# A change to a kernel

A Trainium2 kernel in raw Bass. Each change is traced through the code before it is run; then its result is given, and at the end why.

## The inputs

From the reference program:

~~~python
kernel_name = 'mk_seq_preln_d2_jaxref_r8_10a7f3'
~~~

The reference program's inputs, by name, type and shape:

~~~text
L0_attn_x: float32 [4, 512, 256]
L0_attn_Wq: float32 [256, 256]
L0_attn_Wk: float32 [256, 256]
L0_attn_Wv: float32 [256, 256]
L0_attn_Wo: float32 [256, 256]
L0_ffn_W_up: float32 [1024, 256]
L0_ffn_W_gate: float32 [1024, 256]
L0_ffn_W_down: float32 [256, 1024]
L1_attn_w_qkv: float32 [768, 256]
L1_attn_b_qkv: float32 [768]
L1_attn_w_out: float32 [256, 256]
L1_attn_b_out: float32 [256]
L1_ffn_gate_w: float32 [16, 256]
L1_ffn_gate_b: float32 [16]
L1_ffn_w1_shared: float32 [256, 176]
L1_ffn_w2_shared: float32 [176, 256]
L1_ffn_w3_shared: float32 [256, 176]
L1_ffn_w1_routed: float32 [16, 256, 176]
L1_ffn_w2_routed: float32 [16, 176, 256]
L1_ffn_w3_routed: float32 [16, 256, 176]
~~~

## The kernel

This version passes the check below. Parts that the changes do not touch are left out, as marked.

~~~python
from contextlib import ExitStack
import concourse.bass as bass
from concourse import mybir
ALU = mybir.AluOpType
ACT = mybir.ActivationFunctionType
F32 = mybir.dt.float32
F32R = mybir.dt.float32r
BF16 = mybir.dt.bfloat16
X = mybir.AxisListType.X
P = 128
D = 256
KH = D // P
B, T = 4, 512
TJ = T // P
NTOK = B * T
NH, HD = 16, 16
NP = NH // 2
HS = 64
Q_LO, K_LO, AUX = 16, 32, 48
FF = 1024
FM = FF // P
NE, EH = 16, 176
HID = NE * EH
TOP_K = 4
PAIR = 2 * P
NPAIRS = 1 + HID // PAIR
GROUP = 16
NEG = -1.0e30
EPS = 1e-5
TEPS = 1e-8
LOGIT_PAD = 20
XT_Z, XT_LN1, XT_LN2, XT_CTX, XT_LN3 = range(5)
NXT = 5
XT_BANK = {XT_Z: 2, XT_LN1: 0, XT_LN2: 0, XT_CTX: 0, XT_LN3: 4}
XT0_BANK = 2
WO_BANK = (4, 5, 0, 1)
HALF = T // 2
ROUTER_PARTS = 7
ROUTER_PAIR = 1
LN0_AGGR = 4
LAG = 2
T_BANK, PO_BANK = 6, 7
LOGIT_BANK = PO_BANK
TURN_AT = ((0, 0), (1, 1), (2, 1), (3, 1))
def attention_order():
    order = []
    for s in range(-1, NP + LAG + 1):
# ... lines 48 to 52 left out
        for u in range(TJ):
            for place in range(3):
                for kind, p, at in turns:
                    if at == (u, place) and (kind == "turn_out" or 0 <= p < NP):
                        order.append((kind, p, 0))
                if place == 0 and 0 <= s < NP:
# ... lines 59 to 66 left out
ORDER = attention_order()
UNITS = [x for x in ORDER if x[0] in ("score", "scoreT")]
TURNS = [x for x in ORDER if x[0].startswith("turn")]
TURN_READS = {"turn_k": 2, "turn_q": 1, "turn_shifted_q": 1, "turn_out": 1}
N_TURN_READS = sum(TURN_READS[k] for k, _, _ in TURNS)
TERNARY_AT = ((4, 0), (5, 3), (7, 3))
ABS_AT = (("scoreT", 0, 0), ("scoreT", 1, 0), ("scoreT", 3, 0))
NORM3_AT = ORDER[0]
LOGITS_AT = ("score", 0, 1)
Z_AT = ("value", NP - 1, TJ - 2)
assert NORM3_AT[0] == "turn_k"
def turn_reads(event):
    n = TURNS.index(event)
    return sum(TURN_READS[k] for k, _, _ in TURNS[: n + 1])
def unit_slot(unit):
    return UNITS.index(unit) % 3
def load_expert_step(sp, wstage, u, slot, w1, w3, w2, done):
    ats = [w1[:, bass.ts(u, PAIR)], w3[:, bass.ts(u, PAIR)], w2[bass.ts(u, PAIR), :]]
    for k in range(3):
        sp.dma_start(wstage[:, slot, k], ats[k].rearrange("(c p) n -> p c n", p=P)).then_inc(done, 16)
def layers(nc, x, wqkv0, wo0, w_up, w_gate, w_down, wqkv1, bqk1, bv1, wo1, bo1, gate_w, gate_b,
           w1, w3, w2, x3_d, routing_d, stage, below, absout, xt4, big, wstage, kept):
    with ExitStack() as ctx:
        def sb(name, shape, dt=F32):
            return ctx.enter_context(nc.sbuf_tensor(name, shape, dt))
        def sem(name):
            return ctx.enter_context(nc.semaphore(name))
        ps = ctx.enter_context(nc.psum_tensor("ps", [P, 8, 512], F32))
# ... lines 95 to 162 left out
        def by_tokens(bank):
            return ps[:, bank].rearrange("p (k t) -> p k t", k=KH)
# ... lines 165 to 238 left out
        N_CONSTS = 12
        N_ROUTE = 8 + 2 * TJ
        block = ctx.enter_context(nc.Block())
        loads = [wqkv0, wo0, wqkv1, wo1, gate_w, w_up, w_gate, w_down]
        UP, DOWN = 5, 7
        def staged(n):
            rows, cols = loads[n].shape
            c = rows // P
            return stage[:, n % 2, 0:c * cols].rearrange("p (c n) -> p c n", c=c)
        def loaded(eng, n):
            eng.wait_ge(w_loaded[n % 2], 16 * (n // 2 + 1))
        @block.sync
        def _(sp):
            def load_weights(n):
                sp.dma_start(staged(n), loads[n].rearrange("(c p) n -> p c n", p=P)).then_inc(
                    w_loaded[n % 2], 16)
            sp.dma_start(xin[:], x[0:T, :].rearrange("(j p) n -> p j n", p=P)).then_inc(x_loaded, 16)
            load_weights(0)
            load_weights(1)
            sp.dma_start(bqk[:], bqk1).then_inc(bias_loaded, 16)
            sp.dma_start(bv[:], bv1).then_inc(bias_loaded, 16)
            sp.dma_start(bo[:], bo1.to_broadcast([P, D])).then_inc(bias_loaded, 16)
            sp.dma_start(gb[:], gate_b.to_broadcast([P, NE])).then_inc(bias_loaded, 16)
            sp.wait_ge(qkv0_split, 2)
            load_weights(2)
            for n in range(3, len(loads)):
                sp.wait_ge(split_end, n - 2)
                load_weights(n)
            def batch(b, more):
                x3_rows = x3_d[bass.ts(b, T), :].rearrange("(j p) n -> p j n", p=P)
                if more:
                    x_rows = x[bass.ts(b + 1, T), :].rearrange("(j p) n -> p j n", p=P)
                    sp.wait_ge(x1_ready, b * TJ + TJ)
                    sp.dma_start(xin[:], x_rows).then_inc(x_loaded, 16)
                sp.wait_ge(x3_ready, b * TJ + TJ)
                sp.dma_start(x3_rows, xres[:]).then_inc(x3_stored, 16)
            with sp.Fori(0, B - 1) as b:
                batch(b, True)
            batch(B - 1, False)
            sp.wait_ge(xt_psum, (B - 1) * 2 * NXT + 2 * XT_CTX + 2)
            load_expert_step(sp, wstage, 0, 0, w1, w3, w2, first_loaded)
            load_expert_step(sp, wstage, 1, 1, w1, w3, w2, first_loaded)
            sp.wait_ge(first_loaded, 96)
            sp.wait_ge(x3_stored, 16 * B)
        @block.gpsimd
        def _(pool):
            def rstd_of(count, k):
                for g in range(2):
                    tiles = slice(2 * g, 2 * g + 2)
                    pool.wait_ge(aggr_done[k], TJ * count - 2 + 2 * g)
                    pool.tensor_tensor(vareps[:, k, tiles], mv[:, k, tiles, 1], epsc[:, tiles], ALU.add)\
                        .then_inc(vareps_done[k], 1)
                    pool.wait_ge(vareps_done[k], 2 * count - 1 + g)
                    pool.tensor_tensor(rstd[:, k, tiles], vareps[:, k, tiles], halfc[:, tiles], ALU.pow)\
                        .then_inc(rstd_done[k], 1)
# ... lines 294 to 318 left out
            def prepare_weights():
# ... lines 320 to 325 left out
                for k in range(3):
                    pool.wait_ge(abs_summed, k + 1)
                    pool.partition_all_reduce(abstot[:, k:k + 1], abssum[:, k:k + 1], P,
                                              bass.bass_isa.ReduceOp.add).then_inc(scale_step, 1)
                    pool.wait_ge(scale_step, 4 * k + 1)
                    pool.tensor_scalar(tscale[:, k:k + 1], abstot[:, k:k + 1], 1.0 / (FF * D), TEPS,
                                       ALU.mult, ALU.add).then_inc(scale_step, 1)
                    pool.wait_ge(scale_step, 4 * k + 2)
                    pool.tensor_scalar(thalf[:, k:k + 1], tscale[:, k:k + 1], 0.5, 0.0,
                                       ALU.mult, ALU.add).then_inc(scale_step, 1)
                    pool.tensor_scalar(tnhalf[:, k:k + 1], tscale[:, k:k + 1], -0.5, 0.0,
                                       ALU.mult, ALU.add).then_inc(scale_step, 1)
                    pool.wait_ge(scale_step, 4 * k + 4)
                    if k == 2:
# ... lines 340 to 343 left out
            def pads():
                pool.memset(qkt[:, :, 0:NH, AUX:HS].bitcast(F32), 0.0).then_inc(pads_ready, 1)
                pool.memset(qkt[:, :, NH:2 * NH, AUX:AUX + 2].bitcast(F32), 1.0).then_inc(pads_ready, 1)
                pool.memset(qkt[:, :, NH:2 * NH, AUX + 2:HS].bitcast(F32), 0.0).then_inc(pads_ready, 1)
            def rest(b, more):
# ... lines 349 to 358 left out
                pool.tensor_tensor(xres[:], xres[:], bo[:].rearrange("p (a n) -> p a n", a=1).to_broadcast([P, TJ, D]),
                                   ALU.add).then_inc(bias_added, 1)
                if more:
                    pool.wait_ge(xt_psum, b * 2 * NXT + 2 * XT_CTX + 2)
                    pool.tensor_tensor(pfence[:], epsc[:, 0:1], epsc[:, 0:1], ALU.add)
                    pads()
                rstd_of(b * 3 + 3, 1)
# ... lines 366 to 372 left out
        def _(dve):
            def statistics(k, j, src):
                dve.bn_stats(stats[:, k, j], src[:, j]).then_inc(stats_done[k], 1)
            def aggregate(count, k, tiles):
                dve.wait_ge(stats_done[k], TJ * count - TJ + tiles[-1] + 1)
                dve.memset(fence[:], 0.0)
                for j in tiles:
                    dve.bn_aggr(mv[:, k, j], stats[:, k, j]).then_inc(aggr_done[k], 1)
            def normalised(count, k, src):
                for j in range(TJ):
                    if j % 2 == 0:
                        dve.wait_ge(rstd_done[k], 2 * count - 1 + j // 2)
                    dve.tensor_scalar(xn[:, j], src[:, j], mv[:, k, j, 0:1], rstd[:, k, j:j + 1],
                                      ALU.subtract, ALU.mult).then_inc(xn_ready[k], 1)
            def tile_statistics(b, n, j, ready):
                dve.wait_ge(ready, b * TJ + j + 1)
                statistics(1, j, xres)
                if j % 2:
                    aggregate(b * 3 + n, 1, (j - 1, j))
            def low_half(b, t, kh, bias=None):
                bank = ps[:, XT_BANK[t] + kh]
                dve.wait_ge(xt_hi, b * 2 * NXT + 2 * t + kh + 1)
                if bias is None:
                    dve.tensor_tensor(xt[:, 1, kh], bank, xt[:, 0, kh].bitcast(F32), ALU.subtract)\
                        .then_inc(xt_lo, 1)
                else:
                    dve.scalar_tensor_tensor(xt[:, 1, kh], bank, bias, xt[:, 0, kh].bitcast(F32),
                                             ALU.add, ALU.subtract).then_inc(xt_lo, 1)
            def low_tokens(b, t, g):
                at = slice(HALF * g, HALF * (g + 1))
                dve.wait_ge(xt_hi, b * 2 * NXT + 2 * t + g + 1)
                dve.tensor_tensor(xt[:, 1, :, at], by_tokens(XT_BANK[t] + g), xt[:, 0, :, at].bitcast(F32),
                                  ALU.subtract).then_inc(xt_lo, 1)
            def low_halves0(b):
                for g in range(2):
                    at = slice(HALF * g, HALF * (g + 1))
                    dve.wait_ge(xt0_hi, b * 2 + g + 1)
                    dve.tensor_tensor(xt0[:, 1, :, at], by_tokens(XT0_BANK + g),
                                      xt0[:, 0, :, at].bitcast(F32), ALU.subtract).then_inc(xt0_lo, 1)
            def low_heads(b, j):
                dve.wait_ge(qk_hi, b * 8 + 2 * j + 2)
                bank = ps[:, 2 * (j % 2)].rearrange("p (h c) -> p h c", h=2 * NH)
                dve.tensor_tensor(qkt[:, j, 0:NH, Q_LO:Q_LO + HD], bank[:, 0:NH],
                                  qkt[:, j, 0:NH, 0:HD].bitcast(F32), ALU.subtract).then_inc(qk_lo, 1)
                dve.tensor_tensor(qkt[:, j, NH:2 * NH, K_LO:K_LO + HD], bank[:, NH:2 * NH],
                                  qkt[:, j, NH:2 * NH, 0:HD].bitcast(F32), ALU.subtract).then_inc(qk_lo, 1)
            def attention(b, first):
                for event in ORDER:
                    kind, p, u = event
                    if kind == "turn_k":
# ... lines 423 to 425 left out
                        dve.tensor_copy(kb[P // 2:P, p % 4], ps[P // 2:P, T_BANK]).then_inc(turn_read, 1)
                        if event == NORM3_AT and not first:
                            low_norm3(b - 1)
                    elif kind == "score":
# ... lines 430 to 434 left out
                        if u == TJ - 1:
# ... lines 436 to 439 left out
                            dve.tensor_tensor(qkt[:, :, 2 * p:2 * p + 2, AUX + 1], negm[:, p % 2],
                                              aux.bitcast(F32), ALU.subtract).then_inc(m_ready, 1)
                        if first and (p, u) in TERNARY_AT:
                            k = TERNARY_AT.index((p, u))
                            w = (tup, tgate, tdown)[k]
                            dve.wait_ge(below_done, k + 1)
                            dve.scalar_tensor_tensor(w[:, :, :].rearrange("p c n -> p (c n)"), stage[:, (UP + k) % 2],
                                                     thalf[:, k:k + 1], below[:, k % 2], ALU.is_gt, ALU.subtract)\
                                .then_inc(split_end, 1)
                        if not first and p >= ROUTER_PAIR and TJ * (p - ROUTER_PAIR) + u < ROUTER_PARTS:
                            router(b - 1, TJ * (p - ROUTER_PAIR) + u)
                    elif kind == "turn_out":
# ... lines 452 to 462 left out
                low_half(b, XT_Z, 1)
                if not first:
                    dve.wait_ge(x3_stored, b * 16)
                for j in range(TJ):
                    dve.wait_ge(attn_psum, b * TJ + j + 1)
                    dve.tensor_tensor(xres[:, j], ps[:, WO_BANK[j], 0:D], xin[:, j], ALU.add).then_inc(x1_ready, 1)
                    if j:
                        tile_statistics(b, 1, j - 1, x1_ready)
            def feed_forward(b, more):
# ... lines 472 to 486 left out
                for j in range(TJ):
# ... lines 488 to 490 left out
                    dve.scalar_tensor_tensor(xres[:, j], ps[:, 4 + j, 0:D], tsgd[:, 0:1], xres[:, j],
                                             ALU.mult, ALU.add).then_inc(x2_ready, 1)
                    if j:
                        tile_statistics(b, 2, j - 1, x2_ready)
            def second_attention(b):
                for m in range(4):
                    dve.wait_ge(qk1_hi, b * 4 + m + 1)
                    dve.scalar_tensor_tensor(qk1[:, 1, m], ps[:, m], bqk[:, m:m + 1], qk1[:, 0, m].bitcast(F32),
                                             ALU.add, ALU.subtract).then_inc(qk1_lo, 1)
                for j in range(TJ):
                    dve.wait_ge(v1_hi, b * TJ + j + 1)
                    dve.tensor_tensor(v1[:, 1, j], ps[:, 4 + j, 0:D], v1[:, 0, j].bitcast(F32), ALU.subtract)\
                        .then_inc(v1_lo, 1)
                def maximum(j):
                    dve.wait_ge(s1_psum, b * TJ + j + 1)
                    dve.tensor_reduce(nm1[:, j:j + 1], ps[:, j], X, ALU.max, negate=True).then_inc(nm1_part, 1)
                    dve.wait_ge(nm1_part, b * TJ + j + 1)
                    dve.tensor_scalar(nm1s[:, j:j + 1], nm1[:, j:j + 1], 1.0 / 16, None, ALU.mult)\
                        .then_inc(nm1_ready, 1)
                def normalise(j):
                    dve.wait_ge(exp1_done, b * TJ + j + 1)
                    dve.reciprocal(ri1[:, j:j + 1], rs1[:, j:j + 1]).then_inc(ri1_done, 1)
                    dve.wait_ge(ri1_done, b * TJ + j + 1)
                    dve.tensor_scalar(p1[:, j], p1[:, j], ri1[:, j:j + 1], None, ALU.mult).then_inc(p1_ready, 1)
# ... lines 515 to 525 left out
                for j in range(TJ):
                    dve.wait_ge(out1_psum, b * TJ + j + 1)
                    if j == 0:
                        dve.wait_ge(bias_added, b + 1)
                    dve.tensor_tensor(xres[:, j], ps[:, 4 + j, 0:D], xres[:, j], ALU.add).then_inc(x3_ready, 1)
                    if j:
                        tile_statistics(b, 3, j - 1, x3_ready)
            def low_norm3(b):
                for g in range(2):
                    low_tokens(b, XT_LN3, g)
            def router(b, part):
                at = b * N_ROUTE
                s = score[:, :, 0:NE]
                if part == 0:
                    dve.wait_ge(elog_done, b + 1)
                    dve.tensor_scalar(prob[:], elog[:], 1.0, None, ALU.add).then_inc(route, 1)
                    dve.wait_ge(route, at + 1)
                    dve.reciprocal(elog[:], prob[:]).then_inc(route, 1)
                elif part == 1:
                    dve.wait_ge(route, at + 2)
                    dve.tensor_tensor(s, elog[:], gb[:].rearrange("p (a e) -> p a e", a=1).to_broadcast(
                        [P, TJ, NE]), ALU.add).then_inc(route, 1)
                elif part == 2:
                    dve.wait_ge(route, at + 3)
                    dve.memset(fence[:], 0.0)
                    for j in range(TJ):
                        dve.max(top8[:, j], score[:, j]).then_inc(route, 1)
                elif part == 3:
                    dve.wait_ge(route, at + 3 + TJ)
                    dve.tensor_reduce(topsum[:], top8[:, :, 0:TOP_K], X, ALU.add).then_inc(route, 1)
                    dve.tensor_copy(top4[:, :, 0:TOP_K], top8[:, :, 0:TOP_K]).then_inc(route, 1)
                elif part == 4:
                    dve.wait_ge(route, at + 5 + TJ)
                    dve.reciprocal(topinv[:], topsum[:]).then_inc(route, 1)
                    for j in range(TJ):
                        dve.match_replace(others[:, j], top4[:, j], score[:, j], -3.0e38).then_inc(route, 1)
                elif part == 5:
                    dve.wait_ge(route, at + 6 + 2 * TJ)
                    dve.tensor_tensor(prob[:], others[:, :, 0:NE], s, ALU.not_equal).then_inc(route, 1)
                    dve.wait_ge(route, at + 7 + 2 * TJ)
                    dve.tensor_tensor(prob[:], prob[:], s, ALU.mult).then_inc(route, 1)
                else:
                    dve.wait_ge(route, at + 8 + 2 * TJ)
                    dve.tensor_tensor(probs[:], prob[:], topinv[:].rearrange(
                        "p (j a) -> p j a", a=1).to_broadcast([P, TJ, NE]), ALU.mult).then_inc(probs_ready, 1)
# ... lines 571 to 612 left out
        def _(act):
            def high_half(b, t, kh, bias=None):
                bank = ps[:, XT_BANK[t] + kh]
                act.wait_ge(xt_psum, b * 2 * NXT + 2 * t + kh + 1)
                if bias is None:
                    act.activation(xt[:, 0, kh], bank, ACT.Copy).then_inc(xt_hi, 1)
                else:
                    act.activation(xt[:, 0, kh], bank, ACT.Identity, bias=bias).then_inc(xt_hi, 1)
            def high_tokens(b, t, g):
                at = slice(HALF * g, HALF * (g + 1))
                act.wait_ge(xt_psum, b * 2 * NXT + 2 * t + g + 1)
                act.activation(xt[:, 0, :, at], by_tokens(XT_BANK[t] + g), ACT.Copy).then_inc(xt_hi, 1)
            def high_halves0(b):
                for g in range(2):
                    at = slice(HALF * g, HALF * (g + 1))
                    act.wait_ge(xt0_psum, b * 2 + g + 1)
                    act.activation(xt0[:, 0, :, at], by_tokens(XT0_BANK + g), ACT.Copy).then_inc(xt0_hi, 1)
            def high_heads(b):
                for j in range(TJ):
                    act.wait_ge(qkv_psum, b * TJ + j + 1)
                    bank = ps[:, 2 * (j % 2)].rearrange("p (h a c) -> p h a c", h=2 * NH, a=1)
                    act.activation(qkt[:, j, 0:NH, 0:AUX].rearrange("p h (a c) -> p h a c", c=HD)[:, :, 0:3:2],
                                   bank[:, 0:NH].to_broadcast([P, NH, 2, HD]), ACT.Copy).then_inc(qk_hi, 1)
                    act.activation(qkt[:, j, NH:2 * NH, 0:AUX].rearrange("p h (a c) -> p h a c", c=HD)[:, :, 0:2],
                                   bank[:, NH:2 * NH].to_broadcast([P, NH, 2, HD]), ACT.Copy).then_inc(qk_hi, 1)
                    act.activation(vh[:, j, :, 0:HD], ps[:, 2 * (j % 2) + 1, 0:D].rearrange("p (h c) -> p h c", h=NH),
                                   ACT.Copy).then_inc(v_ready, 1)
            def keep_routing(b):
                rows = routing_d[:, bass.ts(b, T)].rearrange("(e g) n -> e g n", e=NE)
                act.wait_ge(probt_psum, b + 1)
                act.activation(probt[:], ps[0:NE, T_BANK], ACT.Copy).then_inc(probt_ready, 1)
                act.wait_ge(probt_ready, b + 1)
                act.dma_start(rows, probt[:].rearrange("e (g n) -> e g n", g=1).to_broadcast([NE, EH // GROUP, T]))\
                    .then_inc(kept, 16)
            def attention(b, first):
                for event in ORDER:
                    kind, p, u = event
                    if kind in ("turn_k", "turn_q", "turn_shifted_q"):
# ... lines 651 to 664 left out
                        act.activation(to, ps[0:rows, T_BANK], ACT.Copy).then_inc(turn_read, 1)
                        if event == NORM3_AT and not first:
                            high_norm3(b - 1)
                    elif kind == "scoreT":
# ... lines 669 to 676 left out
                    elif kind == "copy_out":
# ... lines 678 to 680 left out
                        act.activation(ot[:, p % 2], ps[:, PO_BANK], ACT.Copy).then_inc(out_copied, 1)
                    if first and event in ABS_AT:
                        k = ABS_AT.index(event)
                        loaded(act, UP + k)
                        act.activation(absout[:], stage[:, (UP + k) % 2, :], ACT.Abs,
                                       accum_out=abssum[:, k:k + 1]).then_inc(abs_summed, 1)
                    if event == LOGITS_AT and not first:
                        keep_norm3(b - 1)
                    if event == Z_AT:
                        if not first:
                            act.wait_ge(kept, b * 32 - 16)
                        high_half(b, XT_Z, 0)
                high_half(b, XT_Z, 1)
                if not first:
                    keep_routing(b - 1)
            def feed_forward(b):
                def high(m):
                    act.wait_ge(hid_done, b * FM + m + 1)
                    act.activation(hs[:, 0, m], hid[:, m % 2], ACT.Copy).then_inc(h_hi, 1)
# ... lines 700 to 738 left out
            def high_norm3(b):
                for g in range(2):
                    high_tokens(b, XT_LN3, g)
            def keep_norm3(b):
                act.wait_ge(xt_lo, b * 2 * NXT + 2 * NXT)
                act.dma_start(xt4[:, bass.ts(b, 2 * KH)].bitcast(F32), xt[:].rearrange("p l k t -> p (l k) t").bitcast(F32))\
                    .then_inc(kept, 16)
                act.wait_ge(logits_psum, b + 1)
                act.activation(elog[:], ps[:, LOGIT_BANK, 0:TJ * NE].rearrange("p (j e) -> p j e", j=TJ), ACT.Exp,
                               scale=-1.0).then_inc(elog_done, 1)
# ... lines 749 to 761 left out
        def _(pe):
            def turn_half(bank, kh, src):
                for j in range(TJ):
                    mm = pe.transpose(ps[:, bank + kh, P * j:P * (j + 1)], src[:, j, P * kh:P * (kh + 1)], ident[:])
                mm.then_inc(xt_psum, 1)
            def turn_norm(bank, done, ready, count):
                for j in range(TJ):
                    pe.wait_ge(ready, count + j + 1)
                    for kh in range(KH):
                        mm = pe.transpose(by_tokens(bank + j // 2)[:, kh, P * (j % 2):P * (j % 2 + 1)],
                                          xn[:, j, P * kh:P * (kh + 1)], ident[:])
                    if j % 2:
                        mm.then_inc(done, 1)
            def halves_ready(b, t):
                for kh in range(KH):
                    pe.wait_ge(xt_lo, b * 2 * NXT + 2 * t + kh + 1)
            def product(out, left, right, start=True, stop=True):
                terms = [(l, r, kh) for kh in range(KH) for l, r in ((0, 0), (1, 0), (0, 1))]
                for n, (l, r, kh) in enumerate(terms):
                    mm = pe.matmul(out, left(l, kh), right(r, kh), start=start and n == 0,
                                   stop=stop and n == len(terms) - 1)
                return mm
            def x_tile(j):
                return lambda part, kh: xt[:, part, kh, P * j:P * (j + 1)]
            def turn_norm0(b):
                turn_norm(XT0_BANK, xt0_psum, xn_ready[0], b * TJ)
# ... lines 788 to 795 left out
                    def tokens(part, kh):
                        return xt0[:, part, kh, P * j:P * (j + 1)]
# ... lines 798 to 800 left out
            def turn_probs(b):
                pe.wait_ge(probs_ready, b + 1)
                for j in range(TJ):
                    mm = pe.transpose(ps[0:NE, T_BANK, P * j:P * (j + 1)], probs[:, j], ident[:])
                mm.then_inc(probt_psum, 1)
            def turn_norm3(b):
                turn_norm(XT_BANK[XT_LN3], xt_psum, xn_ready[1], b * 12 + 2 * TJ)
            def attention(b, first):
                pe.wait_ge(qk_lo, b * 8 + 8)
                pe.wait_ge(pads_ready, b * 3 + 3)
                for event in ORDER:
# ... lines 812 to 839 left out
                        for h, keys in enumerate((ka, kb)):
                            if kind == "score":
                                w, d = P * (u + 1), P * u
                                pe.matmul(ps[:, 2 * s + h, 0:w], q1[:, p % 2, P * u:P * (u + 1)],
                                          keys[:, p % 4, 0:w], start=True, stop=False)
                                mm = pe.matmul(ps[:, 2 * s + h, d:d + P], identb[:], mask_q[:],
                                               start=False, stop=True)
                            else:
                                w = T - P * u
                                pe.matmul(ps[:, 2 * s + h, 0:w], keys[:, p % 4, P * u:P * (u + 1)],
                                          q2[:, p % 2, P * u:T], start=True, stop=False)
                                mm = pe.matmul(ps[:, 2 * s + h, 0:P], identb[:], mask_k[:],
                                               start=False, stop=True)
                        mm.then_inc(scored if kind == "score" else scored_t, 1)
                    elif kind == "value":
                        n = TJ * p + u
                        w = T - P * u
                        pe.wait_ge(exp_done, b * 32 + n + 1)
                        if n == 0 and not first:
                            pe.wait_ge(elog_done, b)
                        if p % 2 == 0 and u == 0 and p:
                            pe.wait_ge(out_copied, b * 4 + p // 2)
                        for h in range(2):
                            at = 32 * (2 * (p % 2) + h)
                            mm = pe.matmul(ps[at:at + 32, PO_BANK, P * u:T], vh[:, u, 2 * p + h],
                                           pt[:, n % 3, h, 0:w], start=u == 0, stop=u == TJ - 1)
                        mm.then_inc(pv_done, 1)
                    if not first and event == NORM3_AT:
                        turn_norm3(b - 1)
                    if not first and event == LOGITS_AT:
                        logits(b - 1)
                    if event == Z_AT:
                        pe.wait_ge(turn_read, b * N_TURN_READS + turn_reads(("turn_out", 1, 0)))
                        turn_half(XT_BANK[XT_Z], 0, xn)
                pe.wait_ge(turn_read, b * N_TURN_READS + N_TURN_READS)
                turn_half(XT_BANK[XT_Z], 1, xn)
                if not first:
                    turn_probs(b - 1)
                pe.wait_ge(split_end, 1)
                for kh in range(KH):
                    pe.wait_ge(xt_lo, b * 2 * NXT + 2 * XT_Z + kh + 1)
                    for j in range(TJ):
                        for l, r in ((0, 0), (1, 0), (0, 1)):
                            mm = pe.matmul(ps[:, WO_BANK[j], 0:D], x_tile(j)(l, kh), wo0s[:, r, kh],
                                           start=kh == 0 and l == 0 and r == 0, stop=kh == 1 and r == 1)
                        if kh == 1:
                            mm.then_inc(attn_psum, 1)
                if not first:
                    pe.wait_ge(probt_ready, b)
            def feed_forward(b):
                halves_ready(b, XT_LN1)
                pe.wait_ge(split_end, 7)
                def down(m):
                    pe.wait_ge(h_lo, b * FM + m + 1)
                    for j in range(TJ):
                        for part in range(2):
                            mm = pe.matmul(ps[:, 4 + j, 0:D], hs[:, part, m, P * j:P * (j + 1)], tdown[:, m],
                                           start=m == 0 and part == 0, stop=m == FM - 1 and part == 1)
                        if m == FM - 1:
                            mm.then_inc(down_psum, 1)
                for m in range(FM + 2):
                    if m < FM:
                        r = m % 2
                        if m >= 2:
                            pe.wait_ge(hid_done, b * FM + m - 1)
                        for w, bank in ((tup, 2 * r), (tgate, 2 * r + 1)):
                            for kh in range(KH):
                                for part in range(2):
                                    mm = pe.matmul(ps[:, bank], w[:, kh, P * m:P * (m + 1)], xt[:, part, kh],
                                                   start=kh == 0 and part == 0, stop=kh == 1 and part == 1)
                            mm.then_inc(up_psum, 1)
                    if m >= 2:
                        down(m - 2)
            def second_attention(b, more):
                halves_ready(b, XT_LN2)
                pe.wait_ge(split_end, 2)
                for m in range(4):
                    if more and m == XT0_BANK:
                        pe.wait_ge(xt0_lo, b * 2 + 4)
                    product(ps[:, m], lambda part, kh: wq1[:, part, kh, P * m:P * (m + 1)],
                            lambda part, kh: xt[:, part, kh]).then_inc(qk1_psum, 1)
                for j in range(TJ):
                    product(ps[:, 4 + j, 0:D], x_tile(j), lambda part, kh: wq1[:, part, kh, 2 * D:3 * D])\
                        .then_inc(v1_psum, 1)
                pe.wait_ge(qk1_lo, b * 4 + 4)
                for j in range(TJ):
                    product(ps[:, j], lambda part, kh: qk1[:, part, kh, P * j:P * (j + 1)],
                            lambda part, kh: qk1[:, part, 2 + kh]).then_inc(s1_psum, 1)
                pe.wait_ge(v1_lo, b * TJ + TJ)
                for j in range(TJ):
                    pe.wait_ge(p1_ready, b * TJ + j + 1)
                    for i in range(TJ):
                        mm = pe.transpose(ps[:, 4 + i, P * j:P * (j + 1)], p1[:, j, P * i:P * (i + 1)], ident[:])
                    mm.then_inc(pt1_psum, 1)
                for hh in range(KH):
                    for i in range(TJ):
                        if hh == 0:
                            pe.wait_ge(pt1_lo, b * TJ + i + 1)
                        for l, r in ((0, 0), (1, 0), (0, 1)):
                            mm = pe.matmul(ps[:, hh], v1[:, l, i, P * hh:P * (hh + 1)], ptr[:, r, i],
                                           start=i == 0 and l == 0 and r == 0, stop=i == TJ - 1 and r == 1)
                    mm.then_inc(xt_psum, 1)
                halves_ready(b, XT_CTX)
                pe.wait_ge(split_end, 3)
                for j in range(TJ):
                    product(ps[:, 4 + j, 0:D], x_tile(j), lambda part, kh: wo1s[:, part, kh]).then_inc(out1_psum, 1)
            def logits(b):
                halves_ready(b, XT_LN3)
                pe.wait_ge(split_end, 4)
                for j in range(TJ):
                    mm = product(ps[:, LOGIT_BANK, NE * j:NE * (j + 1)], x_tile(j), lambda part, kh: gws[:, part, kh])
                mm.then_inc(logits_psum, 1)
            def rest(b, more):
                turn_norm(XT_BANK[XT_LN1], xt_psum, xn_ready[1], b * 12 + 0)
                feed_forward(b)
                if more:
                    turn_norm0(b + 1)
                turn_norm(XT_BANK[XT_LN2], xt_psum, xn_ready[1], b * 12 + 4)
                second_attention(b, more)
                if more:
                    project(b + 1)
                else:
                    turn_norm3(b)
                    logits(b)
            pe.wait_ge(consts, 4)
            turn_norm0(0)
            pe.wait_ge(qkv0_split, 2)
            project(0)
            pe.wait_ge(consts, N_CONSTS)
            attention(0, True)
            with pe.Fori(0, B - 1) as b:
                rest(b, True)
                attention(b + 1, False)
            rest(B - 1, False)
            turn_probs(B - 1)
def experts(nc, w1, w3, w2, x3_d, routing_d, xt4, wstage, kept, out):
    with ExitStack() as ctx:
        def sb(name, shape, dt=F32):
            return ctx.enter_context(nc.sbuf_tensor(name, shape, dt))
        def sem(name):
            return ctx.enter_context(nc.semaphore(name))
        ps = ctx.enter_context(nc.psum_tensor("eps", [P, 8, 512], F32))
        routing = sb("routing", [P, 2, 2, NTOK])
        x3 = sb("x3", [P, NTOK // P, D])
        acc = sb("acc", [P, KH, NTOK])
        ident = sb("eident", [P, P])
        w13s = sb("w13s", [P, 2, 2, 2, KH, PAIR], F32R)
        w2s = sb("w2s", [P, 2, 2, 2, D], F32R)
        h1 = sb("h1", [P, 2, T])
        gate = sb("gate", [P, 2, T])
        act_h = sb("act_h", [P, 2, T])
        y = sb("y", [P, 2, T])
        ys = sb("ys", [P, 4, 2, T], F32R)
        zeroed = sem("e_zeroed")
        ident_ready = sem("e_ident_ready")
        routing_loaded = [sem("routing_loaded_even"), sem("routing_loaded_odd")]
        x3_loaded = sem("x3_loaded")
        w_loaded = [sem("e_w_loaded_even"), sem("e_w_loaded_odd")]
        w_hi = sem("e_w_hi")
        w_lo = sem("e_w_lo")
        up_psum = sem("e_up_psum")
        h1_copied = sem("h1_copied")
        gate_done = sem("gate_done")
        silu_done = sem("e_silu_done")
        y_ready = sem("y_ready")
        y_hi = sem("y_hi")
        y_lo = sem("y_lo")
        y_used = sem("y_used")
        half_psum = sem("half_psum")
        acc_zeroed = sem("acc_zeroed")
        acc_done = sem("acc_done")
        acc_turned = sem("acc_turned")
        summed = sem("summed")
        stored = sem("stored")
        block = ctx.enter_context(nc.Block())
        NU = 2 * B
        LOOPS = (NPAIRS - 2) // 2
        def steps(eng, step):
            step(0, 0)
            with eng.Fori(0, LOOPS) as k:
                step(2 * k + 1, 1)
                step(2 * k + 2, 0)
            step(NPAIRS - 1, 1)
        @block.sync
        def _(sp):
            def load_routing(u, slot):
                for s in range(2):
                    at = (2 * u + s - 2) * (P // GROUP)
                    rows = routing_d[bass.ds(at, P // GROUP), :].rearrange("(g a) n -> g a n", a=1)
                    sp.dma_start(routing[:, slot, s], rows.to_broadcast([P // GROUP, GROUP, NTOK]))\
                        .then_inc(routing_loaded[slot], 16)
            def load(u, slot):
                sp.wait_ge(y_ready, NU * (u - 1))
                load_expert_step(sp, wstage, u, slot, w1, w3, w2, w_loaded[slot])
                load_routing(u, slot)
            sp.wait_ge(kept, 32 * B)
            load_routing(1, 1)
            sp.dma_start(x3[:], x3_d.rearrange("(j p) n -> p j n", p=P)).then_inc(x3_loaded, 16)
            with sp.Fori(1, LOOPS + 1) as k:
                load(2 * k, 0)
                load(2 * k + 1, 1)
            for c in range(B):
                sp.wait_ge(summed, c + 1)
                sp.dma_start(out[bass.ts(c, T), :].rearrange("(j p) n -> p j n", p=P),
                             x3[:, TJ * c:TJ * (c + 1)]).then_inc(stored, 16)
            sp.wait_ge(stored, 16 * B)
        @block.gpsimd
        def _(pool):
            pool.memset(ident[:], 0.0).then_inc(zeroed, 1)
            pool.wait_ge(zeroed, 1)
            pool.affine_select(out=ident[:], in_=ident[:], compare_op=ALU.not_equal, fill=1.0, base=0,
                               pattern=[[-1, P]], channel_multiplier=1).then_inc(ident_ready, 1)
            def split_low(u, slot):
                pool.wait_ge(w_hi, 2 * u + 2)
                pool.tensor_tensor(w13s[:, slot, 1], wstage[:, slot, 0:2], w13s[:, slot, 0].bitcast(F32),
                                   ALU.subtract).then_inc(w_lo, 1)
                pool.tensor_tensor(w2s[:, slot, 1], wstage[:, slot, 2], w2s[:, slot, 0].bitcast(F32), ALU.subtract)\
                    .then_inc(w_lo, 1)
            def step(u, slot):
                for n in range(NU):
                    pool.wait_ge(y_hi, NU * u + n + 1)
                    pool.tensor_tensor(ys[:, n % 4, 1], y[:, n % 2], ys[:, n % 4, 0].bitcast(F32), ALU.subtract)\
                        .then_inc(y_lo, 1)
                    if n == 3 and not (isinstance(u, int) and u == NPAIRS - 1):
                        split_low(u + 1, 1 - slot)
            split_low(0, 0)
            steps(pool, step)
        @block.scalar
        def _(act):
            def split(slot, round_):
                if round_ is not None:
                    act.wait_ge(w_loaded[slot], 48 * round_)
                act.activation(w13s[:, slot, 0], wstage[:, slot, 0:2], ACT.Copy).then_inc(w_hi, 1)
                act.activation(w2s[:, slot, 0], wstage[:, slot, 2], ACT.Copy).then_inc(w_hi, 1)
            def step(u, slot, next_round, shared=False, last=False):
                for n in range(NU):
                    r = n % 2
                    act.wait_ge(up_psum, NU * u + n + 1)
                    if shared:
                        if n >= 2:
                            act.wait_ge(y_ready, n - 1)
                        act.activation(h1[:, r], ps[:, 3 * r], ACT.Silu).then_inc(h1_copied, 1)
                    else:
                        act.activation(h1[:, r], ps[:, 3 * r], ACT.Copy).then_inc(h1_copied, 1)
                        act.wait_ge(gate_done, NU * (u - 1) + n + 1)
                        act.activation(act_h[:, r], gate[:, r], ACT.Silu).then_inc(silu_done, 1)
                    act.wait_ge(y_ready, NU * u + n + 1)
                    if not (shared and n < 4):
                        act.wait_ge(y_used, NU * u + n - 3)
                    act.activation(ys[:, n % 4, 0], y[:, r], ACT.Copy).then_inc(y_hi, 1)
                    if n == 3 and not last:
                        if not shared:
                            act.wait_ge(y_used, NU * u)
                        split(1 - slot, next_round)
            split(0, None)
            step(0, 0, None, shared=True)
            with act.Fori(0, LOOPS) as k:
                step(2 * k + 1, 1, k + 1)
                step(2 * k + 2, 0, k + 1)
            step(NPAIRS - 1, 1, None, last=True)
        @block.vector
        def _(dve):
            def accumulate(c, chunk):
                dve.wait_ge(half_psum, c + 1)
                dve.tensor_tensor(acc[:, 0, bass.ts(chunk, T)], ps[:, 6], acc[:, 0, bass.ts(chunk, T)], ALU.add)\
                    .then_inc(acc_done, 1)
                dve.wait_ge(y_used, 2 * c + 2)
                dve.tensor_tensor(acc[:, 1, bass.ts(chunk, T)], ps[:, 7], acc[:, 1, bass.ts(chunk, T)], ALU.add)\
                    .then_inc(acc_done, 1)
            def step(u, slot, routed_round):
                shared = isinstance(u, int) and u == 0
                for n in range(NU):
                    r = n % 2
                    dve.wait_ge(h1_copied, NU * u + n + 1)
                    if shared:
                        if n >= 2:
                            dve.wait_ge(y_lo, n - 1)
                        dve.tensor_tensor(y[:, r], ps[:, 3 * r + 1], h1[:, r], ALU.mult).then_inc(y_ready, 1)
                    else:
                        dve.tensor_tensor(gate[:, r], ps[:, 3 * r + 1], h1[:, r], ALU.mult).then_inc(gate_done, 1)
                        if n == 0:
                            dve.wait_ge(routing_loaded[slot], 32 * routed_round)
                        dve.wait_ge(y_lo, NU * u + n - 1)
                        dve.wait_ge(silu_done, NU * (u - 1) + n + 1)
                        tokens = bass.ts(n // 2, T)
                        dve.tensor_tensor(y[:, r], routing[:, slot, n % 2, tokens], act_h[:, r], ALU.mult)\
                            .then_inc(y_ready, 1)
                    if n % 2 and not (shared and n == 1):
                        c = n // 2 - 1
                        if c < 0:
                            accumulate(B * u - 1, B - 1)
                        else:
                            accumulate(B * u + c, c)
            dve.memset(acc[:], 0.0).then_inc(acc_zeroed, 1)
            dve.wait_ge(acc_zeroed, 1)
            step(0, 0, None)
            with dve.Fori(0, LOOPS) as k:
                step(2 * k + 1, 1, k + 1)
                step(2 * k + 2, 0, k + 1)
            step(NPAIRS - 1, 1, LOOPS + 1)
            accumulate(B * NPAIRS - 1, B - 1)
            dve.wait_ge(x3_loaded, 16)
            for c in range(B):
                dve.wait_ge(acc_turned, c + 1)
                rows = x3[:, TJ * c:TJ * (c + 1)]
                at = 4 * (c % 2)
                dve.tensor_tensor(rows, ps[:, at:at + 2].rearrange("p a (j n) -> p (a j) n", j=2), rows, ALU.add)\
                    .then_inc(summed, 1)
        @block.tensor
        def _(pe):
            def up(u, slot, n):
                r, c, s = n % 2, n // 2, n % 2
                shared = isinstance(u, int) and u == 0
                if not (shared and n < 2):
                    pe.wait_ge(y_ready, NU * u + n - 1)
                if n == 0:
                    pe.wait_ge(w_hi, 2 * u + 2)
                    pe.wait_ge(w_lo, 2 * u + 2)
                for k in range(2):
                    terms = [(l, q, kh) for kh in range(KH) for l, q in ((0, 0), (1, 0), (0, 1))]
                    for i, (l, q, kh) in enumerate(terms):
                        mm = pe.matmul(ps[:, 3 * r + k], w13s[:, slot, l, k, kh, P * s:P * (s + 1)],
                                       xt4[:, 2 * KH * c + KH * q + kh], start=i == 0, stop=i == len(terms) - 1)
                mm.then_inc(up_psum, 1)
            def down(u, slot, n):
                c, s = n // 2, n % 2
                shared = isinstance(u, int) and u == 0
                if s == 0 and not (shared and n == 0):
                    pe.wait_ge(acc_done, 2 * (B * u + c))
                pe.wait_ge(y_lo, NU * u + n + 1)
                for half in range(KH):
                    for l, q in ((0, 0), (1, 0), (0, 1)):
                        mm = pe.matmul(ps[:, 6 + half], w2s[:, slot, l, s, P * half:P * (half + 1)], ys[:, n % 4, q],
                                       start=s == 0 and l == 0 and q == 0, stop=s == 1 and q == 1)
                    if s == 1 and half == 0:
                        mm.then_inc(half_psum, 1)
                mm.then_inc(y_used, 1)
            def step(u, slot):
                shared = isinstance(u, int) and u == 0
                for n in range(NU):
                    up(u, slot, n)
                    if n >= 2:
                        down(u, slot, n - 2)
                    elif not shared:
                        down(u - 1, 1 - slot, NU - 2 + n)
            steps(pe, step)
            down(NPAIRS - 1, 1, NU - 2)
            down(NPAIRS - 1, 1, NU - 1)
            pe.wait_ge(ident_ready, 1)
            for c in range(B):
                pe.wait_ge(acc_done, 2 * (B * (NPAIRS - 1) + c + 1))
                if c == 0:
                    pe.wait_ge(y_ready, NU * NPAIRS)
                if c >= 2:
                    pe.wait_ge(summed, c - 1)
                for j in range(TJ):
                    for half in range(KH):
                        at = D * (j % 2) + P * half
                        first = T * c + P * j
                        mm = pe.transpose(ps[:, 4 * (c % 2) + j // 2, at:at + P], acc[:, half, first:first + P],
                                          ident[:])
                mm.then_inc(acc_turned, 1)
def program(nc, t, out):
    x3_d = nc.dram_tensor("x3_kept", [NTOK, D], F32).ap()
    routing_d = nc.dram_tensor("routing_kept", [HID // GROUP, NTOK], F32).ap()
    with ExitStack() as ctx:
        with nc.sbuf_tensor("stage", [P, 2, 2048], F32) as stage, nc.sbuf_tensor("below", [P, 2, 2048], BF16) as below, \
                nc.sbuf_tensor("absout", [P, 2048], BF16) as absout:
            pass
        xt4 = ctx.enter_context(nc.sbuf_tensor("xt4", [P, B * 2 * KH, T], F32R))
        with nc.sbuf_tensor("wstage", [P, 2, 3, 2, PAIR], F32) as wstage:
            pass
        big = ctx.enter_context(nc.sbuf_tensor("big", [P, 8192], F32R))
        kept = ctx.enter_context(nc.semaphore("kept"))
        layers(nc, t["x"], t["wqkv0"], t["wo0"], t["w_up"], t["w_gate"], t["w_down"], t["wqkv1"], t["bqk1"], t["bv1"],
               t["wo1"], t["bo1"], t["gate_w"], t["gate_b"], t["w1"], t["w3"], t["w2"], x3_d, routing_d,
               stage, below, absout, xt4, big, wstage, kept)
        experts(nc, t["w1"], t["w3"], t["w2"], x3_d, routing_d, xt4, wstage, kept, out)
def kernel(**inputs):
    import numpy as np
    import concourse.bacc as bacc
    from concourse.bass_utils import run_bass_kernel_spmd as run
    a = {k: np.asarray(v) for k, v in inputs.items()}
    def padded(shared, axis):
        fill = [(0, 0), (0, 0)]
        fill[axis] = (0, PAIR - EH)
        return np.pad(shared, fill)
    def by_input(routed):
        return routed.transpose(1, 0, 2).reshape(D, HID)
    wqkv1, bqkv1 = a["L1_attn_w_qkv"], a["L1_attn_b_qkv"]
    arrays = {
        "x": a["L0_attn_x"].reshape(NTOK, D),
        "wqkv0": np.concatenate([a["L0_attn_Wq"].T, a["L0_attn_Wk"].T, a["L0_attn_Wv"].T], 1),
        "wo0": a["L0_attn_Wo"].T,
        "w_up": a["L0_ffn_W_up"].T,
        "w_gate": a["L0_ffn_W_gate"].T,
        "w_down": a["L0_ffn_W_down"].T,
        "wqkv1": wqkv1.T,
        "bqk1": bqkv1[0:2 * D].reshape(4, P).T,
        "bv1": bqkv1[2 * D:3 * D].reshape(2, P).T,
        "wo1": a["L1_attn_w_out"].T,
        "bo1": a["L1_attn_b_out"].reshape(1, D),
        "gate_w": a["L1_ffn_gate_w"].T,
        "gate_b": a["L1_ffn_gate_b"].reshape(1, NE),
        "w1": np.concatenate([padded(a["L1_ffn_w1_shared"], 1), by_input(a["L1_ffn_w1_routed"])], 1),
        "w3": np.concatenate([padded(a["L1_ffn_w3_shared"], 1), by_input(a["L1_ffn_w3_routed"])], 1),
        "w2": np.concatenate([padded(a["L1_ffn_w2_shared"], 0), a["L1_ffn_w2_routed"].reshape(HID, D)], 0),
    }
    arrays = {k: np.ascontiguousarray(v) for k, v in arrays.items()}
    nc = bacc.Bacc("TRN2", target_bir_lowering=False, num_devices=1)
    t = {k: nc.dram_tensor(k + "_in", v.shape, F32, kind="ExternalInput").ap() for k, v in arrays.items()}
    out = nc.dram_tensor("out", [NTOK, D], F32, kind="ExternalOutput").ap()
    program(nc, t, out)
    r = run(nc, [{k + "_in": v for k, v in arrays.items()}], core_ids=[0])
    return r.results[0]["out"].reshape(B, T, D)
~~~

## The check

Each version is built for the chip and then run in the instruction-level simulator with its race detector on. The run must end, and the outputs must be finite and agree with the reference within bounds. A version can fail by a data race, a semaphore race, a deadlock, NaN or inf, wrong values, a read of memory that it has not written, or a refusal by the build. The simulator fills memory that was never written with NaN and refuses most reads of bytes that still belong to an earlier tile. The race detector takes semaphore waits and drains, with what follows from them, as order. Queue order serves between TensorE's matmuls and transposes, except in the row-tile case below; on another engine it does not order a compute instruction's write after an earlier compute instruction's read, whatever the distance. It also counts as data races, when nothing orders them, two engines on one PSUM bank and 32-partition quadrant, reads included; two matmuls from different row tiles of one tiling mode into one bank and quadrant; and two Pool instructions in which different Q7 cores both read or both write the same 16 partitions, the cores being counted from each operand's start partition. A wait on an engine's compute instruction covers its earlier compute instructions. Most reads of SBUF or PSUM bytes last written under another tensor's name are refused, padding included.

## Change 1, to the kernel above

~~~diff
--- before.py
+++ after.py
@@ -1012,6 +1012,7 @@
         summed = sem("summed")
         stored = sem("stored")
         block = ctx.enter_context(nc.Block())
+        SUM_BANKS = ((6, 7), (2, 5))
         NU = 2 * B
         LOOPS = (NPAIRS - 2) // 2
         def steps(eng, step):
@@ -1101,10 +1102,10 @@
         def _(dve):
             def accumulate(c, chunk):
                 dve.wait_ge(half_psum, c + 1)
-                dve.tensor_tensor(acc[:, 0, bass.ts(chunk, T)], ps[:, 6], acc[:, 0, bass.ts(chunk, T)], ALU.add)\
+                dve.tensor_tensor(acc[:, 0, bass.ts(chunk, T)], ps[:, SUM_BANKS[chunk % 2][0]], acc[:, 0, bass.ts(chunk, T)], ALU.add)\
                     .then_inc(acc_done, 1)
                 dve.wait_ge(y_used, 2 * c + 2)
-                dve.tensor_tensor(acc[:, 1, bass.ts(chunk, T)], ps[:, 7], acc[:, 1, bass.ts(chunk, T)], ALU.add)\
+                dve.tensor_tensor(acc[:, 1, bass.ts(chunk, T)], ps[:, SUM_BANKS[chunk % 2][1]], acc[:, 1, bass.ts(chunk, T)], ALU.add)\
                     .then_inc(acc_done, 1)
             def step(u, slot, routed_round):
                 shared = isinstance(u, int) and u == 0
@@ -1142,7 +1143,7 @@
             for c in range(B):
                 dve.wait_ge(acc_turned, c + 1)
                 rows = x3[:, TJ * c:TJ * (c + 1)]
-                at = 4 * (c % 2)
+                at = 3 * (c % 2)
                 dve.tensor_tensor(rows, ps[:, at:at + 2].rearrange("p a (j n) -> p (a j) n", j=2), rows, ALU.add)\
                     .then_inc(summed, 1)
         @block.tensor
@@ -1164,12 +1165,12 @@
             def down(u, slot, n):
                 c, s = n // 2, n % 2
                 shared = isinstance(u, int) and u == 0
-                if s == 0 and not (shared and n == 0):
-                    pe.wait_ge(acc_done, 2 * (B * u + c))
+                if s == 0 and not (shared and c < 2):
+                    pe.wait_ge(acc_done, 2 * (B * u + c - 1))
                 pe.wait_ge(y_lo, NU * u + n + 1)
                 for half in range(KH):
                     for l, q in ((0, 0), (1, 0), (0, 1)):
-                        mm = pe.matmul(ps[:, 6 + half], w2s[:, slot, l, s, P * half:P * (half + 1)], ys[:, n % 4, q],
+                        mm = pe.matmul(ps[:, SUM_BANKS[c % 2][half]], w2s[:, slot, l, s, P * half:P * (half + 1)], ys[:, n % 4, q],
                                        start=s == 0 and l == 0 and q == 0, stop=s == 1 and q == 1)
                     if s == 1 and half == 0:
                         mm.then_inc(half_psum, 1)
@@ -1196,7 +1197,7 @@
                     for half in range(KH):
                         at = D * (j % 2) + P * half
                         first = T * c + P * j
-                        mm = pe.transpose(ps[:, 4 * (c % 2) + j // 2, at:at + P], acc[:, half, first:first + P],
+                        mm = pe.transpose(ps[:, 3 * (c % 2) + j // 2, at:at + P], acc[:, half, first:first + P],
                                           ident[:])
                 mm.then_inc(acc_turned, 1)
 def program(nc, t, out):
~~~

### Trace

1. The hunks in order.
 - Hunk 1 adds the Python constant `SUM_BANKS = ((6, 7), (2, 5))` inside `experts`.
 - Hunk 2 makes the DVE `accumulate` read banks `SUM_BANKS[chunk % 2][0]` and `[1]` in place of 6 and 7.
 - Hunk 3 moves the DVE's final read to `at = 3 * (c % 2)`: banks 0-1 or 3-4, formerly 0-1 or 4-5.
 - Hunk 4 makes `down` write `SUM_BANKS[c % 2][half]`. It relaxes the wait to `acc_done >= 2 * (B * u + c - 1)` and skips it for `shared and c < 2`.
 - Hunk 5 moves the final transposes to banks `3 * (c % 2) + j // 2`.

2. Name and scope. `SUM_BANKS` is bound in `experts` before the block functions run, and `down` and `accumulate` close over it. The index `c` in `down` is `n // 2` with Python `n`. The index `chunk` in `accumulate` is Python too (`c` or `B - 1`). Only the count argument of `accumulate` can be a loop expression, and it does not index the tuple. The new wait expression has the same form as `NU * u + n - 1`.

3. Bank map of `experts`. `up` writes `ps[:, 3 * r + k]`: banks 0,1 for r=0 and 3,4 for r=1. ACT reads banks 0 and 3 (`ps[:, 3 * r]`); DVE reads 1 and 4 (`ps[:, 3 * r + 1]`). Banks 2 and 5 belonged to no loop step before, so all eight banks now have disjoint roles in the loop: 0,1,3,4 for up, and 6,7 and 2,5 for sums.

4. Do writer and reader choose the same pair? Let C = B*u + c. Since B = 4, C and c share parity. `down` n=0,1 gives c=0, banks 6,7; n=2,3 gives c=1, banks 2,5; n=4,5 gives 6,7; n=6,7 gives 2,5. In DVE step 0, n=3 calls accumulate(0,0) on 6,7, n=5 accumulate(1,1) on 2,5, and n=7 accumulate(2,2) on 6,7. In step u=1, n=1 calls accumulate(3,3) on 2,5, matching `down(u - 1, ..., 7)`. The closing `accumulate(B * NPAIRS - 1, B - 1)` uses 2,5, and PE's last `down` has c=3. The pairs agree.

5. Is the relaxed wait strong enough against overwriting a sum still being read? Chunk C reuses the banks of C-2. The value 2*(C-1) means accumulates 0 through C-2 have both increments.
 - C=0 and C=1: no wait, and no earlier sum in those banks.
 - C=2 (u=0, n=4): wait 2, so accumulate 0 is done.
 - C=3 is executed from step u=1 as `down(u - 1, ...)`; u-1 is an expression, so `shared` is False. The wait is 2*(0+3-1)=4, so accumulates 0 and 1 are done; chunk 1 held banks 2,5.
 - C=4 (u=1, c=0): wait 6, so 0, 1, 2 are done.
 - A middle trip u=5, c=1, C=21: wait 40, so 0..19 are done, and 19 was the previous user.
 - Last: NPAIRS = 1 + 2816/256 = 12, u=11, c=3, C=47: wait 92, so 0..45.
 Every reuse is covered by its exact predecessor.

6. Can DVE read before the data is complete, or beside a PE write? `accumulate` waits `half_psum >= C+1`, attached to the last matmul of half 0 at s=1. PE matmuls complete in program order, so that bank is finished. Half 1 is in the other bank of the pair and is read after `y_used >= 2C+2`. Meanwhile PE may start chunk C+1, which is in the other pair; chunk C+2 is blocked by `acc_done >= 2(C+1)`. No bank is shared by PE and DVE at once.

7. Does interleaving disturb accumulation? The `start` flag is set only at s=0, l=0, q=0 of each half, and the Trainium skill's PSUM page says it clears the bits of its own 2 KiB bank only. Between s=0 and s=1 of one chunk, PE issues `up` only into 3,4. The group in flight keeps its bits. Each output is all 512 columns and 128 partitions, so banks 2 and 5 are fully written under `eps` before being read.

8. Did the old stricter wait order anything else?
 - `acc` read-modify-write: accumulate C touches the chunk last written by C-4. DVE's wait on `half_psum` C+1 follows PE's wait for accumulates through C-2, so C-4 is completed and visible. For C=0..3 the memset is waited on through `acc_zeroed`.
 - `ys` reuse is guarded by `y_used, NU * u + n - 3`.
 - `w2s` and `w13s` reuse is guarded by `y_used, NU * u` before `split`; `split_low` follows `w_hi`.
 - `wstage` and `routing` reuse hangs on `y_ready`, with `w_lo` waited by `up`.
 - `h1`, `gate`, `act_h`, `y` hang on `y_ready`, `gate_done`, `silu_done`, `y_lo`.
 None leaned on the old, stricter `acc_done` value.

9. Deadlock? Each `acc_done` target fell by 2 and one wait vanished, so PE blocks no later than before. For down(2c), the needed accumulate C-2 sits at DVE n=2c-1; PE has already issued up(2c+2) and down(2c-1). No cycle arises.

10. First use across the two functions: could PE write bank 2 or 5 while `layers` still reads it? The final `turn_probs(B - 1)` waits `probs_ready`, which DVE increments after its last `router` part, behind `low_norm3` on banks 4,5. `low_tokens` waits `xt_hi`, so ACT's reads of banks 4,5 have ended too. Bank 2 was last read for the `s1` scores, before `exp1_done` and `out1_psum`. PE order carries this into `experts`. The middle of `second_attention` is left out; the printed chain suffices for bank 5, and for bank 2 through the `p1_ready` waits.

11. Tail. PE waits `y_ready >= NU * NPAIRS` at c=0, after every `down`. Every DVE read of banks 1,4 precedes its final `y_ready`, and each gate product waited `h1_copied`, ending ACT's reads of 0,3. Thus 0,1,3,4 are free. DVE may still be accumulating chunk 3 from 2,5 (or chunk 1 from 2,5, chunk 2 from 6,7), which the transposes never touch; the old 4,5 choice would have met bank 5, and the new 3,4 avoids it. For c=0 the banks are 0,1; c=1: 3,4; c=2 waits `summed >= 1` for 0,1; c=3 waits `summed >= 2` for 3,4. DVE reads `ps[:, 0:2]` or `ps[:, 3:5]`, the same pairs and shape. The `acc` waits per chunk, `2 * (B * (NPAIRS - 1) + c + 1)`, still cover each chunk.

12. Weighing. Pairing, reuse distance, accumulation flags and tail banks all agree. The riskiest new access is PE writing chunk C into the pair DVE read for C-2; `pe.wait_ge(acc_done, 2 * (B * u + c - 1))` closes it exactly. The arithmetic order of sums is unchanged, so values should be too. The forecast is that the version passes.

Verdict before the run: it passes the check (chance of passing: 96 in 100).

### Result

The version passed the check.

## Why change 1 passed

A near version failed with a data race:

~~~text
PsumBankConflict: PSUM bank conflict (core 0): DVE READ(eps) and the earlier PE WRITE(eps) both use PSUM bank 5, partitions 0-31, and nothing orders them: the earlier instruction is PE instruction #5088 and engine DVE is only synchronized with PE instructions through #5072.
Prior Instruction I-6322 :  PE Matmult out=[dt.float32@eps_set+2944:[[4096, 128], [1, 128]]] in=[dt.float32@eident_set:[[128, 128], [1, 128]], dt.float32@acc_set+2944:[[4096, 128], [1, 128]]] start_tensor_calc=True stop_tensor_calc=True is_transpose=True tile_size=(128, 128) tile_position=(0, 0)  update:S[acc_turned]++1
[cut]
~~~

From that version to this one:

~~~diff
--- before.py
+++ after.py
@@ -1144,5 +1144,5 @@
                 dve.wait_ge(acc_turned, c + 1)
                 rows = x3[:, TJ * c:TJ * (c + 1)]
-                at = 4 * (c % 2)
+                at = 3 * (c % 2)
                 dve.tensor_tensor(rows, ps[:, at:at + 2].rearrange("p a (j n) -> p (a j) n", j=2), rows, ALU.add)\
                     .then_inc(summed, 1)
@@ -1198,5 +1198,5 @@
                         at = D * (j % 2) + P * half
                         first = T * c + P * j
-                        mm = pe.transpose(ps[:, 4 * (c % 2) + j // 2, at:at + P], acc[:, half, first:first + P],
+                        mm = pe.transpose(ps[:, 3 * (c % 2) + j // 2, at:at + P], acc[:, half, first:first + P],
                                           ident[:])
                 mm.then_inc(acc_turned, 1)
~~~

The place most likely to break is the tail. `SUM_BANKS` puts odd chunks in banks 2 and 5, and the last `accumulate(B * NPAIRS - 1, B - 1)` reads them. For c=1 the transposes wait only for `acc_done` 2*(4*11+2)=92, so chunk 45 is done but chunk 47 need not be.

With `3 * (c % 2)` in both the PE transpose and the DVE's `at`, the tail uses banks 0-1 and 3-4, which no sum uses. Their earlier readers are covered by `pe.wait_ge(y_ready, NU * NPAIRS)`.

The near version had `4 * (c % 2)`, so banks 4-5. Its message names `eps_set+2944`, bank 5 column 384, and `acc_set+2944`, half 1, token 896: the last transpose of c=1. The DVE read is likely chunk 47's half 1. With eight transposes per c, #5072 is the last `down` matmul, which is what `y_used` 96 covers.

The rule is the check's: two engines on one PSUM bank and quadrant need an order. The Trainium skill's PSUM page gives the same hazard for the chip. In the starting kernel banks 4-5 were harmless because sums used only 6 and 7.

Inside the loop, `acc_done >= 2 * (B * u + c - 1)` covers exactly the sum two chunks back, the pair's previous user.

The trace in hindsight. The forecast was right. Steps 5 and 11 decided it: reuse two chunks apart, and tail banks clear of 2 and 5. One part of step 11 is false: "or chunk 1 from 2,5". That accumulate is issued at n=5, before the last `y_ready`, so the wait for 96 covers it; only chunks 2 and 3 can be pending. Step 10 rested partly on left-out lines for the order of the last `low_norm3`, the router and the scores; the pass settles that doubt for the simulator only.

To carry over. When a change moves accumulators to other PSUM banks and loosens their wait, recheck the epilogue's banks as well as the loop's: list which sums may still be unread at each epilogue write, from the exact wait values.
